# A change to a kernel

A Trainium2 kernel in raw Bass. Each change is traced through the code before it is run; then its result is given, and at the end why.

## The inputs

From the reference program:

~~~python
kernel_name = 'mk_macaron_d1_jaxref_r8_57b42b'
~~~

The reference program's inputs, by name, type and shape:

~~~text
L0_attn_x: float32 [32, 256, 128]
L0_attn_W_qk: float32 [128, 256]
L0_attn_b_qk: float32 [256]
L0_attn_W_v: float32 [128, 256]
L0_attn_b_v: float32 [256]
L0_attn_W_g: float32 [128, 256]
L0_attn_b_g: float32 [256]
L0_attn_W_o: float32 [256, 128]
L0_attn_b_o: float32 [128]
L0_ffn_Wfc_s: float32 [128, 512]
L0_ffn_bfc_s: float32 [512]
L0_ffn_Wproj_s: float32 [512, 128]
L0_ffn_bproj_s: float32 [128]
L0_ffn_Wr: float32 [128, 8]
L0_ffn_Wfc: float32 [8, 128, 512]
L0_ffn_bfc: float32 [8, 512]
L0_ffn_Wproj: float32 [8, 512, 128]
L0_ffn_bproj: float32 [8, 128]
~~~

## The kernel

This version passes the check below. Parts that the changes do not touch are left out, as marked.

~~~python
from contextlib import ExitStack
import numpy as np
import concourse.bass as bass
from concourse import mybir
F32 = mybir.dt.float32
F32R = mybir.dt.float32r
U32 = mybir.dt.uint32
I32 = mybir.dt.int32
ALU = mybir.AluOpType
ACT = mybir.ActivationFunctionType
AX = mybir.AxisListType
ds = bass.ds
P = 128
SEQ = 256
HEADS, KD, VD = 16, 8, 16
VB = HEADS * VD
HID = 512
NE = 8
EX = NE + 1
JOB = 512
SUB = JOB // P
CH = HID // P
TOKENS = 32 * SEQ
MOST = TOKENS // JOB
HALF_JOBS = MOST + NE - 1
JOBS = 2 * HALF_JOBS
LN_EPS = 1e-5
RMS_EPS = float(np.finfo(np.float32).eps)
DENOM_LO, DENOM_HI = 1.0, 50000.0
# ... lines 30 to 36 stand in the diff
C_LOWER = C_IOTA + NE
C_FULL = C_LOWER + NE * NE
C_JOB = C_FULL + MOST
C_SAME = C_JOB + HALF_JOBS
C_END = C_SAME + 2 * P
def ffn_phase(nc, m, name, load, store):
    tiles = m["tokens"] // JOB
# ... lines 44 to 47 left out
    with ctx:
        def sb(n, shape, dt=F32):
            return ctx.enter_context(nc.sbuf_tensor(f"{name}_{n}", shape, dt))
        def pb(n, cols=512):
            return ctx.enter_context(nc.psum_tensor(f"{name}_{n}", [P, cols], F32))
        def sem(n):
            return ctx.enter_context(nc.semaphore(f"{name}_{n}"))
        x, w_hi, w_lo, const = m["x"], m["w_hi"], m["w_lo"], m["const"]
        ident, before = const[:, C_ID:C_ID + P], const[:, C_BEFORE:C_BEFORE + P]
# ... lines 57 to 72 left out
        ones = sb("ones", [P, P])
# ... lines 74 to 94 left out
        y_ps, t_ps, b_ps = pb("y"), pb("t"), pb("b")
        r_ps = pb("r", 1024)
        loaded_x = [sem(f"loaded_x{i}") for i in range(3)]
        loaded_small, loaded_const = sem("loaded_small"), sem("loaded_const")
        loaded_w = [sem(f"loaded_w{e}") for e in range(EX)] if load else None
        w_hi_done, w_lo_done = sem("w_hi_done"), sem("w_lo_done")
        cleared, stored, preset = sem("cleared"), sem("stored"), sem("preset")
        stats_step, var_eps, rstd_done, xn_done = sem("stats_step"), sem("var_eps"), sem("rstd_done"), sem("xn_done")
        xn_turned, xf_done, logits_done = sem("xn_turned"), sem("xf_done"), sem("logits_done")
        route, gap_done, egap_done, gate_step = sem("route"), sem("gap_done"), sem("egap_done"), sem("gate_step")
# ... lines 105 to 110 left out
        rows_done, y_stored, x_updated = sem("rows_done"), sem("y_stored"), sem("x_updated")
# ... lines 112 to 116 left out
        STATS = 2 * SUB
        block = ctx.enter_context(nc.Block())
        def first(t):
            return isinstance(t, int) and t == 0
# ... lines 121 to 123 left out
        def _(sp):
# ... lines 125 to 144 left out
            def load_job(t, half=None):
                if not first(t):
                    sp.wait_ge(x_turned, t)
                src = rows_of(m["x_slots"], t, half) if half is not None else xn[:, ds(SUB * t, SUB), :]
# ... lines 149 to 168 left out
        def _(pe):
            def route_turn(t):
# ... lines 171 to 174 left out
                for j in range(SUB):
                    last = pe.transpose(bank[:, j * P:(j + 1) * P], xn[:, SUB * t + j, :], ident)
                last.then_inc(xn_turned, 1)
            def route_logits(t):
                pe.wait_ge(xf_done, t + 1)
                for j in range(SUB):
                    last = pe.matmul(r_ps[:, (SUB * t + j) * NE:(SUB * t + j + 1) * NE], xf[t % 2][:, j * P:(j + 1) * P], wr[:],
                                     start=True, stop=True)
                last.then_inc(logits_done, 1)
            def place():
                pe.wait_ge(route, ROUTE)
                for e in range(NE):
                    last = pe.matmul(t_ps[:, e:e + 1], chosen[:, e, :], ones[:, 0:1], start=True, stop=True)
# ... lines 188 to 197 left out
            def turn(t):
                pe.wait_ge(x_loaded, 16 * (t + 1))
                for j in range(SUB):
                    last = pe.transpose(t_ps[:, j * P:(j + 1) * P], xj[:, j, :], ident)
                last.then_inc(x_turned, 1)
# ... lines 203 to 293 left out
            def take_x(t):
                act.wait_ge(x_turned, t + 1)
                if not first(t):
                    act.wait_ge(up_done, CH * t)
                act.activation(x_hi[:], t_ps[:], ACT.Copy).then_inc(x_hi_done, 1)
# ... lines 299 to 375 left out
        def _(dve):
# ... lines 377 to 424 left out
            def place():
# ... lines 426 to 463 left out
                wide = [P, NE, blocks]
                for half in range(2):
                    cols = slice(half * blocks, (half + 1) * blocks)
# ... lines 467 to 475 left out
            def split_x(t):
                dve.wait_ge(x_hi_done, t + 1)
                dve.tensor_tensor(x_lo[:], t_ps[:], x_hi[:].bitcast(F32), ALU.subtract).then_inc(x_lo_done, 1)
# ... lines 479 to 493 left out
            def update(t):
                dve.wait_ge(y_turned, t + 1)
                rows = x[:, ds(SUB * t, SUB), :].rearrange("p j c -> p (j c)")
                dve.scalar_tensor_tensor(rows, b_ps[:], 0.5, rows, ALU.mult, ALU.add).then_inc(x_updated, 1)
# ... lines 498 to 549 left out
            dve.tensor_scalar(egap1[:], egap[:], 2.0, 2.0, ALU.mult, ALU.add).then_inc(gate_step, 1)
            dve.wait_ge(gate_step, 1)
            dve.reciprocal(gate[:, 0, :], egap1[:]).then_inc(gate_step, 1)
            dve.wait_ge(gate_step, 2)
            dve.tensor_tensor(gate[:, 1, :], gate[:, 0, :], egap[:], ALU.mult).then_inc(gate_step, 1)
            dve.wait_ge(gate_step, 3)
            dve.wait_ge(x_updated, tiles)
# ... lines 557 to 561 left out
        def _(pool):
            pool.wait_ge(preset, 1)
            for t in range(tiles):
                pool.wait_ge(stats_step, STATS * (t + 1))
# ... lines 566 to 571 left out
                pool.tensor_tensor(rstd[t % 2][:], veps[:], half_neg[:], ALU.pow).then_inc(rstd_done, 1)
# ... lines 573 to 584 left out
            pool.tensor_tensor(egap[:], euler[:], gap[:], ALU.pow).then_inc(egap_done, 1)
# ... lines 586 to 598 left out
def retention_phase(nc, m):
    seqs = m["tokens"] // SEQ
    TB = SEQ // P
    ctx = ExitStack()
    with ctx:
        def sb(n, shape, dt=F32):
            return ctx.enter_context(nc.sbuf_tensor(f"ret_{n}", shape, dt))
        def pb(n, shape):
            return ctx.enter_context(nc.psum_tensor(f"ret_{n}", shape, F32))
        def sem(n):
            return ctx.enter_context(nc.semaphore(f"ret_{n}"))
        x, const = m["x"], m["const"]
        ident = const[:, C_ID:C_ID + P]
        mask = sb("mask", [P, CAUSAL])
        decay = sb("decay", [P, 2, SEQ])
        wqk_hi = sb("wqk_hi", [P, 2 * P], F32R)
        wqk_lo = sb("wqk_lo", [P, 2 * P], F32R)
        wvg_hi = sb("wvg_hi", [P, 2 * VB], F32R)
        wvg_lo = sb("wvg_lo", [P, 2 * VB], F32R)
        wo = sb("wo", [P, VB // P, P])
        bqk = sb("bqk", [P, 2])
        bvg = sb("bvg", [P, 2 * VB])
        bo = sb("bo", [P, P])
        f = sb("f", [P, 2, SEQ])
        parts = sb("parts", [P, 2, 2, SEQ], F32R)
# ... lines 624 to 632 stand in the diff
        x_lo = [sb(f"x_lo{i}", [P, SEQ], F32R) for i in range(2)]
        stats = sb("stats", [P, TB, 6])
        mv = sb("mv", [P, TB, 2])
        veps = sb("veps", [P, TB])
        rstd = sb("rstd", [P, TB])
# ... lines 638 to 652 stand in the diff
        p_ps = pb("p", [P, 2, SEQ])
        loaded = sem("loaded")
        split_hi, split_lo, preset = sem("split_hi"), sem("split_lo"), sem("preset")
        stats_step, var_eps, rstd_done, xn_done = sem("stats_step"), sem("var_eps"), sem("rstd_done"), sem("xn_done")
        bias_added = sem("bias_added")
        xn_turned, x_hi_done, x_lo_done = sem("xn_turned"), sem("x_hi_done"), sem("x_lo_done")
        qk_projected, v_projected, g_projected = sem("qk_projected"), sem("v_projected"), sem("g_projected")
        f_done, hi_done, lo_done = sem("f_done"), sem("hi_done"), sem("lo_done")
        qk_spread, qk_loaded = sem("qk_spread"), sem("qk_loaded")
        v_done, g_done = sem("v_done"), sem("g_done")
        scored, mask_done, mixed = sem("scored"), sem("mask_done"), sem("mixed")
        abs_done, summed = sem("abs_done"), sem("summed")
        sums_taken, sums_turned = sem("sums_taken"), sem("sums_turned")
# ... lines 666 to 672 stand in the diff
        def after(b, n):
            return not isinstance(b, int) or b > n
        def before_end(b, n):
            return not isinstance(b, int) or b < seqs - n
        @block.sync
        def _(sp):
            for dst, src in ((w_qk, m["w_qk_dram"]), (w_vg, m["w_vg_dram"]), (bqk[:], m["b_qk_dram"]),
                             (decay[:].rearrange("p k t -> p (k t)"), m["decay_dram"]),
                             (bvg[:], m["b_vg_dram"].partition_broadcast(P)), (mask[:], m["mask_dram"]),
                             (wo[:], m["w_o_dram"]), (bo[:], m["b_o_dram"].partition_broadcast(P))):
                sp.dma_start(dst, src).then_inc(loaded, 16)
            def spread(b, par):
# ... lines 685 to 687 left out
                for copy in range(4):
                    src = parts[:].bitcast(F32).rearrange("p k h t -> p (k h) t")
                    of_q, of_k = copy // 2, 2 + copy % 2
                    sp.dma_start(m["qk_copies"][:, copy], src[:, of_q:of_k + 1:of_k - of_q, :]).then_inc(qk_spread, 16)
                sp.wait_ge(qk_spread, 64 * (b + 1))
                if after(b, 1):
                    sp.wait_ge(scored, PAIRS * (b - 1))
                sp.dma_start(qk[par][:].bitcast(F32).rearrange("p g k t -> p g (k t)"), m["qk_rows"]).then_inc(qk_loaded, 16)
            for b in range(seqs):
                spread(b, b % 2)
        @block.tensor
        def _(pe):
# ... lines 700 to 706 stand in the diff
                    last = pe.transpose(p_ps[:, 0, j * P:(j + 1) * P], xn[:, j, :], ident)
                last.then_inc(xn_turned, 1)
            def project_qk(b, par):
                pe.wait_ge(x_lo_done, b + 1)
                for k in range(2):
                    cols = slice(k * P, (k + 1) * P)
                    pe.matmul(p_ps[:, k, :], wqk_hi[:, cols], x_hi[par][:], start=True, stop=False)
                    pe.matmul(p_ps[:, k, :], wqk_hi[:, cols], x_lo[par][:], start=False, stop=False)
                    last = pe.matmul(p_ps[:, k, :], wqk_lo[:, cols], x_hi[par][:], start=False, stop=True)
                last.then_inc(qk_projected, 1)
            def project_rows(par, cols, done):
                for j in range(TB):
                    hi, lo = (part[par][:, j * P:(j + 1) * P] for part in (x_hi, x_lo))
                    pe.matmul(p_ps[:, j, :], hi, wvg_hi[:, cols], start=True, stop=False)
                    pe.matmul(p_ps[:, j, :], hi, wvg_lo[:, cols], start=False, stop=False)
# ... lines 722 to 782 stand in the diff
                                            r_turned[:, k * SEQ + j * P:k * SEQ + (j + 1) * P], ident)
                last.then_inc(r_back, 1)
            def turn_sums(b):
                pe.wait_ge(sums_taken, b + 1)
                pe.wait_ge(square_done, b + 1)
# ... lines 788 to 799 stand in the diff
                for j in range(TB):
                    for k in range(VB // P):
                        last = pe.matmul(t_ps[:, j * P:(j + 1) * P], gated_t[:, k * SEQ + j * P:k * SEQ + (j + 1) * P],
                                         wo[:, k, :], start=(k == 0), stop=(k == VB // P - 1))
                last.then_inc(out_done, 1)
            def sequence(b, par):
                for p in range(PAIRS):
                    if p < PAIRS - 1:
# ... lines 808 to 864 stand in the diff
            def take_x(b, par):
                act.wait_ge(xn_turned, b + 1)
                act.activation(x_hi[par][:], p_ps[:, 0, :], ACT.Copy).then_inc(x_hi_done, 1)
            def round_qk(b):
                act.wait_ge(f_done, b + 1)
# ... lines 870 to 941 stand in the diff
            def prep_stats(b):
                if not first(b):
                    dve.wait_ge(rstd_done, b)
# ... lines 945 to 947 left out
                dve.wait_ge(stats_step, STATS * b + TB)
# ... lines 949 to 951 left out
            def prep_normalise(b):
                dve.wait_ge(rstd_done, b + 1)
                dve.wait_ge(stats_step, STATS * (b + 1))
                if not first(b):
                    dve.wait_ge(xn_turned, b)
                for j in range(TB):
                    dve.tensor_scalar(xn[:, j, :], x[:, ds(TB * b + j, 1), :].squeeze(1), mv[:, j, 0:1],
                                      rstd[:, j:j + 1], ALU.subtract, ALU.mult).then_inc(xn_done, 1)
            def split_x(b, par):
                dve.wait_ge(x_hi_done, b + 1)
                dve.tensor_tensor(x_lo[par][:], p_ps[:, 0, :], x_hi[par][:].bitcast(F32), ALU.subtract).then_inc(x_lo_done, 1)
            def fold_decay(b):
                dve.wait_ge(qk_projected, b + 1)
                if not first(b):
                    dve.wait_ge(lo_done, b)
                for k in range(2):
                    last = dve.scalar_tensor_tensor(f[:, k, :], p_ps[:, k, :], bqk[:, k:k + 1], decay[:, k, :], ALU.add, ALU.mult)
                last.then_inc(f_done, 1)
            def split_qk(b):
                dve.wait_ge(hi_done, b + 1)
                dve.tensor_tensor(parts[:, :, 1, :], f[:], parts[:, :, 0, :].bitcast(F32), ALU.subtract).then_inc(lo_done, 1)
            def take_v(b, par):
                dve.wait_ge(v_projected, b + 1)
                if after(b, 1):
                    dve.wait_ge(mixed, 2 * (b - 1))
                pairs = "p (q i d) -> p q i d"
                for j in range(TB):
                    last = dve.tensor_tensor(v[par][:, j, :, 0:3:2, :], p_ps[:, j, :].rearrange(pairs, q=PAIRS, i=2),
                                             bvg[:, 0:VB].rearrange(pairs, q=PAIRS, i=2), ALU.add)
                last.then_inc(v_done, 1)
            def take_g(b, par):
                dve.wait_ge(g_projected, b + 1)
                if after(b, 1):
                    dve.wait_ge(r_gated, b - 1)
                dve.tensor_tensor(gates[par][:], p_ps[:], bvg[:, VB:2 * VB].unsqueeze(1).to_broadcast([P, TB, VB]), ALU.add)\
                   .then_inc(g_done, 1)
            def apply_mask(b, p):
# ... lines 989 to 1003 stand in the diff
                dve.scalar_tensor_tensor(denom[:], denom[:], RMS_EPS, denom[:], ALU.mult, ALU.mult).then_inc(norm_step, 1)
            def norm_power(b):
                base = NORM * b
                dve.wait_ge(norm_step, base + 2)
                dve.wait_ge(square_done, b + 1)
                if not first(b):
                    dve.wait_ge(norm_applied, b)
# ... lines 1011 to 1023 stand in the diff
                dve.wait_ge(out_done, b + 1)
                dve.wait_ge(bias_added, b + 1)
                rows = x[:, ds(TB * b, TB), :].rearrange("p j c -> p (j c)")
                dve.tensor_tensor(rows, t_ps[:, 0:SEQ], rows, ALU.add).then_inc(x_updated, 1)
            def sequence(b, par):
# ... lines 1029 to 1066 stand in the diff
                dve.wait_ge(split_hi, k + 1)
                dve.tensor_tensor(lo[:], src, hi[:].bitcast(F32), ALU.subtract).then_inc(split_lo, 1)
            dve.wait_ge(split_lo, 2)
            split_x(0, 0)
# ... lines 1071 to 1092 stand in the diff
            def prep_rstd(b):
                pool.wait_ge(stats_step, STATS * (b + 1))
                if not first(b):
                    pool.wait_ge(xn_done, TB * b)
                pool.tensor_tensor(veps[:], mv[:, :, 1], eps[:], ALU.add).then_inc(var_eps, 1)
                pool.wait_ge(var_eps, b + 1)
                pool.tensor_tensor(rstd[:], veps[:], half_neg[:], ALU.pow).then_inc(rstd_done, 1)
            def add_bias(b):
                pool.wait_ge(xn_done, TB * (b + 1))
                rows = x[:, ds(TB * b, TB), :]
                pool.tensor_tensor(rows, rows, bo[:].unsqueeze(1).to_broadcast([P, TB, P]), ALU.add).then_inc(bias_added, 1)
# ... lines 1104 to 1116 stand in the diff
            prep_rstd(0)
# ... lines 1118 to 1131 stand in the diff
    ctx = ExitStack()
    with ctx:
        def sb(n, shape, dt=F32):
            return ctx.enter_context(nc.sbuf_tensor(n, shape, dt))
        m = {
# ... lines 1137 to 1151 left out
            "mask_dram": mask, "decay_dram": decay,
            "qk_copies": qk_copies.rearrange("(r c) (k t) -> r c k t", c=4, k=2), "qk_rows": qk_copies.rearrange("(g p) n -> p g n", p=P),
            "w_qk_dram": w_qk, "b_qk_dram": b_qk, "w_vg_dram": w_vg, "b_vg_dram": b_vg,
            "w_o_dram": w_o.rearrange("(k p) n -> p k n", p=P), "b_o_dram": b_o,
        }
        ffn_phase(nc, m, "ffn1", load=True, store=False)
        retention_phase(nc, m)
        ffn_phase(nc, m, "ffn2", load=False, store=True)
def causal_mask():
    tri = np.triu(np.ones((P, P)))
    return np.concatenate([tri, tri, np.ones((P, P))], axis=1).astype(np.float32)
def decay_factors():
    gamma = (1.0 - 2.0 ** (-5.0 - np.arange(HEADS)))[:, None]
    at = np.arange(SEQ)[None, :]
    scale = np.sqrt((1.0 - gamma ** (at + 1)) / (1.0 - gamma))
    both = np.stack([gamma ** (at - P) / scale, gamma ** (P - at)], axis=1)
    return np.repeat(both, KD, axis=0).reshape(P, 2 * SEQ).astype(np.float32)
def constants():
    c = np.zeros((P, C_END), np.float32)
    c[:, C_ID:C_ID + P] = np.eye(P)
    c[:, C_BEFORE:C_BEFORE + P] = np.triu(np.ones((P, P)), 1)
    c[:, C_IOTA:C_IOTA + NE] = np.arange(NE) - NE
    c[:, C_LOWER:C_LOWER + NE * NE] = np.tril(np.ones((NE, NE)), -1).reshape(-1)
    c[:, C_FULL:C_FULL + MOST] = JOB * np.arange(MOST)
    c[:, C_JOB:C_JOB + HALF_JOBS] = np.arange(HALF_JOBS)
    half = np.arange(P) // (P // 2)
# ... lines 1178 to 1180 left out
def kernel(L0_attn_x, L0_attn_W_qk, L0_attn_b_qk, L0_attn_W_v, L0_attn_b_v, L0_attn_W_g, L0_attn_b_g,
# ... lines 1182 to 1186 left out
    arrays = {
# ... lines 1188 to 1202 left out
        "biases": np.concatenate([np.concatenate([np.reshape(L0_ffn_bfc_s, (1, CH, P)), np.reshape(L0_ffn_bfc, (NE, CH, P))]),
                                  np.concatenate([np.reshape(L0_ffn_bproj_s, (1, 1, P)), np.reshape(L0_ffn_bproj, (NE, 1, P))])],
                                 axis=1).transpose(2, 0, 1),
# ... lines 1206 to 1219 left out
~~~

## The check

Each version is built for the chip and then run in the instruction-level simulator with its race detector on. The run must end, and the outputs must be finite and agree with the reference within bounds. A version can fail by a data race, a semaphore race, a deadlock, NaN or inf, wrong values, a read of memory that it has not written, or a refusal by the build. The simulator fills memory that was never written with NaN and refuses most reads of bytes that still belong to an earlier tile.

## Change 1, to the kernel above

~~~diff
--- before.py
+++ after.py
@@ -30,7 +30,7 @@
 UP_RING, G_RING = 3, 16
 PAIRS = HEADS // 2
 QT = 4
-S_RING, A_RING = 2, 4
+QUADS, A_RING = HEADS // 4, 2
 ROUTE = 15
 CAUSAL = 3 * P
 C_ID, C_BEFORE, C_IOTA = 0, P, 2 * P
@@ -624,9 +624,9 @@
         qk = [sb(f"qk{i}", [P, QT, 2, SEQ], F32R) for i in range(2)]
         v = [sb(f"v{i}", [P, TB, PAIRS, 3, VD]) for i in range(2)]
         gates = [sb(f"gates{i}", [P, TB, VB]) for i in range(2)]
-        masked = [sb(f"masked{i}", [P, 2, CAUSAL]) for i in range(PAIRS)]
-        absed = [sb(f"absed{i}", [P, 2, CAUSAL]) for i in range(A_RING)]
-        pick = sb("pick", [P, 32 + HEADS // 4 - 1])
+        masked = [sb(f"masked{i}", [P, 4, CAUSAL]) for i in range(QUADS)]
+        absed = [sb(f"absed{i}", [P, 4, CAUSAL]) for i in range(A_RING)]
+        pick = sb("pick", [P, 32 + QUADS - 1])
         sums = sb("sums", [P, SEQ])
         xn = sb("xn", [P, TB, P])
         x_hi = [sb(f"x_hi{i}", [P, SEQ], F32R) for i in range(2)]
@@ -638,15 +638,16 @@
         eps = sb("eps", [P, TB])
         carrier = sb("carrier", [P, 1])
         half_neg = sb("half_neg", [P, TB])
+        power = sb("power", [P, TB * HEADS])
         r_turned = sb("r_turned", [P, TB * VB])
-        r_sb = sb("r_sb", [P, TB * VB])
+        r_sb = [sb(f"r_sb{i}", [P, TB * VB]) for i in range(2)]
         square = sb("square", [P, TB * VB])
         denom = sb("denom", [P, TB * HEADS])
         ssum = sb("ssum", [P, TB * HEADS])
         gated_t = square
         staged = masked[0][:].rearrange("p i c -> p (i c)")
         w_qk, w_vg = staged[:, 0:2 * P], staged[:, 2 * P:2 * P + 2 * VB]
-        s_ps = pb("s", [P, S_RING, 2, 512])
+        s_ps = pb("s", [P, 2, 2, 512])
         r_ps = pb("r", [P, TB * VB])
         a_ps = pb("a", [P, 512])
         t_ps = pb("t", [P, 512])
@@ -666,7 +667,7 @@
         r_evicted, r_back, r_taken, square_done = sem("r_evicted"), sem("r_back"), sem("r_taken"), sem("square_done")
         norm_step, root_done, r_gated, norm_applied = sem("norm_step"), sem("root_done"), sem("r_gated"), sem("norm_applied")
         gated_turned, gated_t_done, out_done, x_updated = sem("gated_turned"), sem("gated_t_done"), sem("out_done"), sem("x_updated")
-        STATS, NORM = 2 * TB, 5
+        STATS, NORM = 2 * TB, 4
         block = ctx.enter_context(nc.Block())
         def first(b):
             return isinstance(b, int) and b == 0
@@ -700,7 +701,7 @@
             def turn(b):
                 pe.wait_ge(xn_done, TB * (b + 1))
                 if isinstance(b, int) and b == 1:
-                    pe.wait_ge(v_done, 1)
+                    pe.wait_ge(g_done, 1)
                 elif not first(b):
                     pe.wait_ge(g_done, b - 1)
                 for j in range(TB):
@@ -722,61 +723,64 @@
                     last = pe.matmul(p_ps[:, j, :], lo, wvg_hi[:, cols], start=False, stop=True)
                 last.then_inc(done, 1)
             def project_v(b, par):
-                pe.wait_ge(f_done, b + 1)
+                if first(b):
+                    pe.wait_ge(f_done, 1)
+                elif before_end(b, 1):
+                    pe.wait_ge(f_done, b + 2)
+                else:
+                    pe.wait_ge(g_done, b)
                 project_rows(par, slice(0, VB), v_projected)
             def project_g(b, par):
-                if before_end(b, 1):
-                    pe.wait_ge(v_done, b + 2)
-                else:
-                    pe.wait_ge(g_done, b)
+                pe.wait_ge(v_done, b + 1)
                 project_rows(par, slice(VB, 2 * VB), g_projected)
             def scores(b, par, p):
                 if p == 0:
                     pe.wait_ge(qk_loaded, 16 * (b + 1))
-                if not first(b) or p >= S_RING:
-                    pe.wait_ge(mask_done, PAIRS * b + p - S_RING + 1)
+                if not first(b) or p >= 2:
+                    pe.wait_ge(mask_done, PAIRS * b + p - 1)
                 for block_of_k in (1, 0):
                     for i in range(2):
                         g, j = (2 * p + i) // 4, (2 * p + i) % 4
                         rows = slice(32 * j, 32 * j + 32)
                         q, k = qk[par][rows, g, 0, block_of_k * P:SEQ], qk[par][rows, g, 1, block_of_k * P:(block_of_k + 1) * P]
-                        out = s_ps[:, p % S_RING, i, P:SEQ] if block_of_k else s_ps[:, p % S_RING, i, SEQ:2 * SEQ]
+                        out = s_ps[:, p % 2, i, P:SEQ] if block_of_k else s_ps[:, p % 2, i, SEQ:2 * SEQ]
                         last = pe.matmul(out, k, q, start=True, stop=True)
                 last.then_inc(scored, 1)
-            def mix(b, par, half):
-                pe.wait_ge(mask_done, PAIRS * b + 4 * half + 4)
-                if half == 0:
-                    pe.wait_ge(v_done, b + 1)
-                    if not first(b):
-                        pe.wait_ge(r_evicted, b)
+            def mix(b, par, half, i):
+                if i == 0:
+                    pe.wait_ge(mask_done, PAIRS * b + 4 * half + 4)
+                    if half == 0:
+                        pe.wait_ge(v_done, b + 1)
+                        if not first(b):
+                            pe.wait_ge(r_evicted, b)
                 base = half * SEQ
-                for i in range(2):
-                    for j in range(TB):
-                        for quarter in range(4):
-                            p = 4 * half + quarter
-                            rows = slice(32 * quarter, 32 * quarter + 32)
-                            values = v[par][:, j, p, i:i + 2, :].rearrange("p a d -> p (a d)")
-                            src = masked[p][:, i, 0:P] if j else masked[p][:, i, P:3 * P]
-                            last = pe.matmul(r_ps[rows, base + j * P:base + SEQ], values, src,
-                                             start=(i == 0 and j == 0), stop=(i == 1 and j == 1))
-                last.then_inc(mixed, 1)
+                for j in range(TB):
+                    for quarter in range(4):
+                        p = 4 * half + quarter
+                        rows = slice(32 * quarter, 32 * quarter + 32)
+                        values = v[par][:, j, p, i:i + 2, :].rearrange("p a d -> p (a d)")
+                        scores_of = masked[p // 2][:, 2 * (p % 2) + i, :]
+                        src = scores_of[:, 0:P] if j else scores_of[:, P:3 * P]
+                        last = pe.matmul(r_ps[rows, base + j * P:base + SEQ], values, src,
+                                         start=(i == 0 and j == 0), stop=(i == 1 and j == 1))
+                if i == 1:
+                    last.then_inc(mixed, 1)
             def add_up(b, r):
-                pe.wait_ge(abs_done, PAIRS * b + 2 * r + 2)
+                pe.wait_ge(abs_done, QUADS * b + r + 1)
                 if r == 0 and not first(b):
                     pe.wait_ge(sums_taken, b)
-                one = pick[:, HEADS // 4 - 1 - r:HEADS // 4 - 1 - r + 32]
+                one = pick[:, QUADS - 1 - r:QUADS - 1 - r + 32]
                 for j in range(TB):
                     for quarter in range(4):
                         rows = slice(32 * quarter, 32 * quarter + 32)
-                        src = absed[(2 * r + quarter // 2) % A_RING]
                         cols = slice(0, P) if j else slice(P, CAUSAL)
-                        last = pe.matmul(a_ps[rows, j * P:SEQ], one, src[:, quarter % 2, cols],
-                                         start=(r == 0 and j == 0), stop=(r == HEADS // 4 - 1 and j == 1))
+                        last = pe.matmul(a_ps[rows, j * P:SEQ], one, absed[r % A_RING][:, quarter, cols],
+                                         start=(r == 0 and j == 0), stop=(r == QUADS - 1 and j == 1))
                 last.then_inc(summed, 1)
             def turn_r(b):
                 pe.wait_ge(r_evicted, b + 1)
-                if not first(b):
-                    pe.wait_ge(x_updated, b)
+                if after(b, 1):
+                    pe.wait_ge(x_updated, b - 1)
                 for j in range(TB):
                     for k in range(VB // P):
                         last = pe.transpose(t_ps[:, j * VB + k * P:j * VB + (k + 1) * P],
@@ -788,12 +792,16 @@
                 for j in range(TB):
                     last = pe.transpose(t_ps[:, j * P:(j + 1) * P], sums[:, j * P:(j + 1) * P], ident)
                 last.then_inc(sums_turned, 1)
-            def turn_gated(b):
+            def turn_gated(b, par):
                 pe.wait_ge(norm_applied, b + 1)
+                if before_end(b, 1):
+                    pe.wait_ge(norm_step, NORM * (b + 1) + 1)
+                else:
+                    pe.wait_ge(x_updated, b)
                 for j in range(TB):
                     for k in range(VB // P):
                         last = pe.transpose(t_ps[:, k * SEQ + j * P:k * SEQ + (j + 1) * P],
-                                            r_sb[:, j * VB + k * P:j * VB + (k + 1) * P], ident)
+                                            r_sb[par][:, j * VB + k * P:j * VB + (k + 1) * P], ident)
                 last.then_inc(gated_turned, 1)
             def project_out(b):
                 pe.wait_ge(gated_t_done, b + 1)
@@ -808,57 +816,67 @@
                         scores(b, par, p + 1)
                     elif before_end(b, 1):
                         scores(b + 1, 1 - par, 0)
+                    if p == 0:
+                        if not first(b):
+                            add_up(b - 1, 2)
+                        if after(b, 2):
+                            turn_gated(b - 3, 1 - par)
                     if p == 1:
-                        if before_end(b, 1):
-                            project_qk(b + 1, 1 - par)
+                        if before_end(b, 2):
+                            turn(b + 2)
                         if not first(b):
-                            mix(b - 1, 1 - par, 1)
-                    if p == 2:
+                            mix(b - 1, 1 - par, 1, 0)
+                    if p == 2 and not first(b):
+                        mix(b - 1, 1 - par, 1, 1)
+                        add_up(b - 1, 3)
+                    if p == 3:
+                        if after(b, 2):
+                            project_out(b - 3)
+                        if before_end(b, 2):
+                            project_qk(b + 2, par)
+                    if p == 4:
+                        add_up(b, 0)
                         if not first(b):
-                            add_up(b - 1, 3)
-                        if after(b, 1):
-                            turn_gated(b - 2)
-                    if p == 3:
-                        if after(b, 1):
-                            project_out(b - 2)
+                            turn_r(b - 1)
+                    if p == 5:
                         if before_end(b, 1):
                             project_v(b + 1, 1 - par)
-                    if p == 4:
-                        add_up(b, 0)
-                    if p == 5:
-                        if not first(b):
-                            turn_r(b - 1)
-                        mix(b, par, 0)
+                        add_up(b, 1)
                     if p == 6:
-                        add_up(b, 1)
-                        project_g(b, par)
+                        mix(b, par, 0, 0)
                         if not first(b):
                             turn_sums(b - 1)
                     if p == 7:
-                        add_up(b, 2)
-                        if before_end(b, 2):
-                            turn(b + 2)
+                        mix(b, par, 0, 1)
+                        if before_end(b, 1):
+                            project_g(b + 1, 1 - par)
             pe.wait_ge(preset, 3)
             pe.wait_ge(split_lo, 2)
             turn(0)
             project_qk(0, 0)
             project_v(0, 0)
+            project_g(0, 0)
             turn(1)
+            project_qk(1, 1)
             scores(0, 0, 0)
-            sequence(0, 0)
-            sequence(1, 1)
-            with pe.Fori(1, seqs // 2 - 1) as two:
+            for b in range(4):
+                sequence(b, b % 2)
+            with pe.Fori(2, seqs // 2 - 2) as two:
                 sequence(2 * two, 0)
                 sequence(2 * two + 1, 1)
-            sequence(seqs - 2, 0)
-            sequence(seqs - 1, 1)
-            mix(seqs - 1, 1, 1)
+            for b in range(seqs - 4, seqs):
+                sequence(b, b % 2)
+            add_up(seqs - 1, 2)
+            turn_gated(seqs - 3, 1)
+            mix(seqs - 1, 1, 1, 0)
+            mix(seqs - 1, 1, 1, 1)
             add_up(seqs - 1, 3)
-            turn_gated(seqs - 2)
-            project_out(seqs - 2)
+            project_out(seqs - 3)
             turn_r(seqs - 1)
             turn_sums(seqs - 1)
-            turn_gated(seqs - 1)
+            turn_gated(seqs - 2, 0)
+            project_out(seqs - 2)
+            turn_gated(seqs - 1, 1)
             project_out(seqs - 1)
         @block.scalar
         def _(act):
@@ -870,72 +888,77 @@
                 if not first(b):
                     act.wait_ge(qk_spread, 64 * b)
                 act.activation(parts[:, :, 0, :], f[:], ACT.Copy).then_inc(hi_done, 1)
-            def magnitudes(b, p):
-                act.wait_ge(mask_done, PAIRS * b + p + 1)
-                quads = HEADS // 4 * b + p // 2 - A_RING // 2 + 1
-                if not first(b) or p >= A_RING:
-                    act.wait_ge(summed, quads)
-                act.activation(absed[p % A_RING][:], masked[p][:], ACT.Abs).then_inc(abs_done, 1)
+            def magnitudes(b, q):
+                act.wait_ge(mask_done, PAIRS * b + 2 * q + 2)
+                if not first(b) or q >= A_RING:
+                    act.wait_ge(summed, QUADS * b + q - A_RING + 1)
+                act.activation(absed[q % A_RING][:], masked[q][:], ACT.Abs).then_inc(abs_done, 1)
             def evict_r(b):
                 act.wait_ge(mixed, 2 * (b + 1))
                 if not first(b):
                     act.wait_ge(r_back, b)
                 act.activation(r_turned[:], r_ps[:], ACT.Copy).then_inc(r_evicted, 1)
-            def take_r(b):
+            def take_r(b, par):
                 act.wait_ge(r_back, b + 1)
-                if not first(b):
-                    act.wait_ge(gated_turned, b)
-                act.activation(r_sb[:], t_ps[:], ACT.Copy).then_inc(r_taken, 1)
-                if not first(b):
-                    act.wait_ge(out_done, b)
+                if after(b, 1):
+                    act.wait_ge(gated_turned, b - 1)
+                act.activation(r_sb[par][:], t_ps[:], ACT.Copy).then_inc(r_taken, 1)
+                if after(b, 1):
+                    act.wait_ge(out_done, b - 1)
                 act.activation(square[:], t_ps[:], ACT.Square).then_inc(square_done, 1)
             def take_sums(b):
-                act.wait_ge(summed, HEADS // 4 * (b + 1))
+                act.wait_ge(summed, QUADS * (b + 1))
                 if not first(b):
                     act.wait_ge(sums_turned, b)
                 act.activation(sums[:], a_ps[:, 0:SEQ], ACT.Copy).then_inc(sums_taken, 1)
             def take_gated(b):
                 act.wait_ge(gated_turned, b + 1)
+                if before_end(b, 1):
+                    act.wait_ge(norm_step, NORM * (b + 1) + 3)
                 act.activation(gated_t[:], t_ps[:], ACT.Copy).then_inc(gated_t_done, 1)
-            def root(b):
-                act.wait_ge(norm_step, NORM * b + 4)
-                act.activation(ssum[:], ssum[:], ACT.Sqrt).then_inc(root_done, 1)
             def sequence(b, par):
                 for p in range(PAIRS):
                     if p == 0:
-                        if before_end(b, 1):
-                            take_x(b + 1, 1 - par)
-                        if after(b, 1):
-                            root(b - 2)
-                    if p == 2 and before_end(b, 1):
-                        round_qk(b + 1)
-                    if p == 3 and after(b, 1):
-                        take_gated(b - 2)
-                    if p == 6 and not first(b):
-                        take_r(b - 1)
-                    magnitudes(b, p)
+                        if not first(b):
+                            magnitudes(b - 1, 3)
+                        if after(b, 2):
+                            take_gated(b - 3)
+                    if p == 1:
+                        if before_end(b, 2):
+                            take_x(b + 2, par)
+                        magnitudes(b, 0)
                     if p == 2 and not first(b):
                         evict_r(b - 1)
-                    if p == 3 and not first(b):
-                        take_sums(b - 1)
+                    if p == 3:
+                        if not first(b):
+                            take_sums(b - 1)
+                        magnitudes(b, 1)
+                    if p == 4:
+                        if before_end(b, 2):
+                            round_qk(b + 2)
+                        if not first(b):
+                            take_r(b - 1, 1 - par)
+                    if p == 5:
+                        magnitudes(b, 2)
             act.wait_ge(loaded, 128)
             act.activation(wqk_hi[:], w_qk, ACT.Copy).then_inc(split_hi, 1)
             act.activation(wvg_hi[:], w_vg, ACT.Copy).then_inc(split_hi, 1)
-            take_x(0, 0)
-            round_qk(0)
-            sequence(0, 0)
-            sequence(1, 1)
-            with act.Fori(1, seqs // 2 - 1) as two:
+            for b in range(2):
+                take_x(b, b)
+                round_qk(b)
+            for b in range(4):
+                sequence(b, b % 2)
+            with act.Fori(2, seqs // 2 - 2) as two:
                 sequence(2 * two, 0)
                 sequence(2 * two + 1, 1)
-            sequence(seqs - 2, 0)
-            sequence(seqs - 1, 1)
-            root(seqs - 2)
+            for b in range(seqs - 4, seqs):
+                sequence(b, b % 2)
+            magnitudes(seqs - 1, 3)
+            take_gated(seqs - 3)
             evict_r(seqs - 1)
+            take_sums(seqs - 1)
+            take_r(seqs - 1, 1)
             take_gated(seqs - 2)
-            take_sums(seqs - 1)
-            take_r(seqs - 1)
-            root(seqs - 1)
             take_gated(seqs - 1)
         @block.vector
         def _(dve):
@@ -989,15 +1012,16 @@
                 dve.wait_ge(scored, PAIRS * b + p + 1)
                 if not first(b):
                     dve.wait_ge(mixed, 2 * (b - 1) + p // 4 + 1)
-                    dve.wait_ge(abs_done, PAIRS * (b - 1) + p + 1)
-                dve.tensor_tensor(masked[p][:], s_ps[:, p % S_RING, :, P:4 * P],
+                    dve.wait_ge(abs_done, QUADS * (b - 1) + p // 2 + 1)
+                heads = slice(2 * (p % 2), 2 * (p % 2) + 2)
+                dve.tensor_tensor(masked[p // 2][:, heads, :], s_ps[:, p % 2, :, P:4 * P],
                                   mask[:].unsqueeze(1).to_broadcast([P, 2, CAUSAL]), ALU.mult).then_inc(mask_done, 1)
             def norm_denominator(b):
                 base = NORM * b
                 dve.wait_ge(sums_turned, b + 1)
                 if not first(b):
                     dve.wait_ge(norm_step, base)
-                taken = t_ps[:, 0:SEQ].rearrange("p (j i k) -> p j i k", j=TB, k=32)[:, :, :, 0:HEADS // 4]
+                taken = t_ps[:, 0:SEQ].rearrange("p (j i k) -> p j i k", j=TB, k=32)[:, :, :, 0:QUADS]
                 dve.tensor_scalar(denom[:].rearrange("p (j k i) -> p j i k", j=TB, i=4), taken, DENOM_LO, DENOM_HI,
                                   ALU.max, ALU.min).then_inc(norm_step, 1)
                 dve.wait_ge(norm_step, base + 1)
@@ -1011,13 +1035,10 @@
                 dve.tensor_reduce(ssum[:], square[:].rearrange("p (h d) -> p h d", d=VD), AX.X, ALU.add).then_inc(norm_step, 1)
                 dve.wait_ge(norm_step, base + 3)
                 dve.scalar_tensor_tensor(ssum[:], ssum[:], 1.0 / VD, denom[:], ALU.mult, ALU.add).then_inc(norm_step, 1)
-            def norm_scale(b):
+            def norm_apply(b, par):
+                wide = r_sb[par][:].rearrange("p (h d) -> p h d", d=VD)
+                dve.wait_ge(r_gated, b + 1)
                 dve.wait_ge(root_done, b + 1)
-                dve.reciprocal(ssum[:], ssum[:]).then_inc(norm_step, 1)
-            def norm_apply(b):
-                wide = r_sb[:].rearrange("p (h d) -> p h d", d=VD)
-                dve.wait_ge(r_gated, b + 1)
-                dve.wait_ge(norm_step, NORM * (b + 1))
                 dve.tensor_tensor(wide, wide, ssum[:].unsqueeze(2).to_broadcast([P, TB * HEADS, VD]), ALU.mult)\
                    .then_inc(norm_applied, 1)
             def update(b):
@@ -1029,38 +1050,37 @@
                 for p in range(PAIRS):
                     apply_mask(b, p)
                     if p == 0:
-                        if before_end(b, 1):
-                            split_x(b + 1, 1 - par)
-                    if p == 1:
-                        if before_end(b, 1):
-                            fold_decay(b + 1)
+                        if not first(b):
+                            take_g(b, par)
+                        if before_end(b, 2):
+                            prep_normalise(b + 2)
+                    if p == 2 and before_end(b, 2):
+                        split_x(b + 2, par)
+                    if p == 3:
+                        if after(b, 2):
+                            update(b - 3)
+                        if before_end(b, 3):
+                            prep_stats(b + 3)
+                    if p == 4 and before_end(b, 2):
+                        fold_decay(b + 2)
+                    if p == 5:
                         if after(b, 1):
-                            norm_scale(b - 2)
-                            norm_apply(b - 2)
-                    if p == 2:
-                        if before_end(b, 1):
-                            split_qk(b + 1)
+                            norm_apply(b - 2, par)
                         if before_end(b, 2):
-                            prep_stats(b + 2)
-                    if p == 4:
-                        if before_end(b, 1):
-                            take_v(b + 1, 1 - par)
-                        if after(b, 1):
-                            update(b - 2)
-                    if p == 5 and before_end(b, 2):
-                        prep_normalise(b + 2)
-                    if p == 6:
-                        take_g(b, par)
+                            split_qk(b + 2)
+                    if p == 6 and before_end(b, 1):
+                        take_v(b + 1, 1 - par)
                     if p == 7 and not first(b):
                         norm_denominator(b - 1)
                         norm_power(b - 1)
             dve.memset(half_neg[:], -0.5)
+            dve.memset(power[:], -0.5)
             dve.memset(eps[:], LN_EPS).then_inc(preset, 1)
             for i in range(2):
                 dve.memset(v[i][:, :, :, 1, :], 0.0)
             dve.memset(pick[:], 0.0).then_inc(preset, 1)
             dve.wait_ge(preset, 2)
-            dve.memset(pick[:, HEADS // 4 - 1:HEADS // 4], 1.0).then_inc(preset, 1)
+            dve.memset(pick[:, QUADS - 1:QUADS], 1.0).then_inc(preset, 1)
             prep_stats(0)
             prep_normalise(0)
             for k, (lo, src, hi) in enumerate(((wqk_lo, w_qk, wqk_hi), (wvg_lo, w_vg, wvg_hi))):
@@ -1071,22 +1091,26 @@
             fold_decay(0)
             split_qk(0)
             take_v(0, 0)
+            take_g(0, 0)
             prep_stats(1)
             prep_normalise(1)
-            sequence(0, 0)
-            sequence(1, 1)
-            with dve.Fori(1, seqs // 2 - 1) as two:
+            split_x(1, 1)
+            fold_decay(1)
+            split_qk(1)
+            prep_stats(2)
+            for b in range(4):
+                sequence(b, b % 2)
+            with dve.Fori(2, seqs // 2 - 2) as two:
                 sequence(2 * two, 0)
                 sequence(2 * two + 1, 1)
-            sequence(seqs - 2, 0)
-            sequence(seqs - 1, 1)
-            norm_scale(seqs - 2)
-            norm_apply(seqs - 2)
-            update(seqs - 2)
+            for b in range(seqs - 4, seqs):
+                sequence(b, b % 2)
+            update(seqs - 3)
+            norm_apply(seqs - 2, 0)
             norm_denominator(seqs - 1)
             norm_power(seqs - 1)
-            norm_scale(seqs - 1)
-            norm_apply(seqs - 1)
+            update(seqs - 2)
+            norm_apply(seqs - 1, 1)
             update(seqs - 1)
         @block.gpsimd
         def _(pool):
@@ -1104,13 +1128,18 @@
             def apply_gates(b, par):
                 pool.wait_ge(r_taken, b + 1)
                 pool.wait_ge(g_done, b + 1)
-                flat = r_sb[:].rearrange("p (j c) -> p j c", j=TB)
+                flat = r_sb[par][:].rearrange("p (j c) -> p j c", j=TB)
                 pool.tensor_tensor(flat, flat, gates[par][:], ALU.mult).then_inc(r_gated, 1)
+            def root(b):
+                pool.wait_ge(norm_step, NORM * (b + 1))
+                pool.tensor_tensor(ssum[:], ssum[:], power[:], ALU.pow).then_inc(root_done, 1)
             def sequence(b, par):
-                if before_end(b, 1):
-                    add_bias(b + 1)
+                if after(b, 1):
+                    root(b - 2)
                 if before_end(b, 2):
-                    prep_rstd(b + 2)
+                    add_bias(b + 2)
+                if before_end(b, 3):
+                    prep_rstd(b + 3)
                 if not first(b):
                     apply_gates(b - 1, 1 - par)
             pool.wait_ge(preset, 3)
@@ -1118,14 +1147,18 @@
             pool.wait_ge(loaded, 128)
             add_bias(0)
             prep_rstd(1)
-            sequence(0, 0)
-            sequence(1, 1)
-            with pool.Fori(1, seqs // 2 - 1) as two:
+            add_bias(1)
+            prep_rstd(2)
+            for b in range(4):
+                sequence(b, b % 2)
+            with pool.Fori(2, seqs // 2 - 2) as two:
                 sequence(2 * two, 0)
                 sequence(2 * two + 1, 1)
-            sequence(seqs - 2, 0)
-            sequence(seqs - 1, 1)
+            for b in range(seqs - 4, seqs):
+                sequence(b, b % 2)
+            root(seqs - 2)
             apply_gates(seqs - 1, 1)
+            root(seqs - 1)
 def build(nc, x, const, mask, decay, w_qk, b_qk, w_vg, b_vg, w_o, b_o, wfc_s, wproj_s, wr, wfc, wproj, biases,
           x_slots, y_slots, qk_copies, out):
     tokens = x.shape[0]
~~~

### Trace

1. Hunks in order.
 - Constants: `QUADS` = 4, `A_RING` = 2, and `S_RING` goes.
 - Buffers: `masked` becomes 4 × [P,4,384], `absed` 2 × [P,4,384]; `power` is new; `r_sb` is doubled; `s_ps` keeps its shape.
 - `NORM` 5→4.
 - PE: new waits in `turn`, `project_v`, `project_g`, `turn_r`, `turn_gated`; `mix` split by `i`; `add_up` by quads; new schedule, with `turn` and `project_qk` two sequences ahead and outputs three behind.
 - ACT: `magnitudes` by quad, `root` gone, new order.
 - DVE: `apply_mask` by quad, `norm_scale` gone, new order.
 - Pool: `root` by `pow`, lookahead of three.
 - Loops: 4 peeled at each end, `Fori(2, 14)` with seqs = 32.

2. Space and shapes. `masked` was 8×768×4 = 24576 bytes and is 4×1536×4 = 24576. `absed` stays 12288. `r_sb` adds 2048 bytes and `power` 128, which is small. PSUM is s 4 banks plus r, a, t, p: 8. `staged` needs 768 of 1536 columns, and fits.

3. Head indexing. Pair p, head i goes to `masked[p // 2][:, 2*(p%2)+i]`. `mix` reads the same place. `add_up` reads `absed[r%2][:, quarter]`, where quarter = 2*(pair%2)+i, matching the old `(2r+quarter//2, quarter%2)`. The indexing agrees.

4. Who protects `p_ps`? In sequence b: `turn(b+2)` at p1, `project_qk(b+2)` p3, `project_v(b+1)` p5, `project_g(b+1)` p7.
 - `turn(b+2)` waits `g_done` ≥ b+1, the read by `take_g(b)`.
 - `project_qk` waits `x_lo_done`; `project_v(c)` waits `f_done` ≥ c+2 = b+3, which is `fold_decay(b+2)`; for c = 31 it waits `g_done` ≥ 31, `take_g(30)`.
 - `project_g` waits `v_done` ≥ c+1.

5. Early exception: `project_qk(1)` stands in the prologue, and `turn(2)` waits only `g_done` ≥ 1. Can it overwrite what `fold_decay(1)` reads? It also waits `xn_done` ≥ 6, from `prep_normalise(2)` in DVE sequence 0. Before it, `split_qk(1)` waits `hi_done` ≥ 2, and `round_qk(1)` waited `f_done` ≥ 2. The read is finished, so the chain closes.

6. `x_hi[par]`: `take_x(b+2)` overwrites what `project_g(b)` read in sequence b-1. It waits `xn_turned`, from a `turn` later on PE; the Trainium skill states that matmuls complete in program order. Closed.

7. `t_ps` in sequence b: `turn_gated(b-3)`, `project_out(b-3)`, `turn_r(b-1)`, `turn_sums(b-1)`.
 - `turn_gated(c)` waits `norm_step` ≥ 4(c+1)+1, the tensor_scalar of `norm_denominator(c+1)`, the last reader.
 - `project_out` waits `gated_t_done`.
 - `turn_r(b-1)` waits `x_updated` ≥ b-2, so `update(b-3)` has read.
 - `turn_sums` waits `square_done`, after both reads of `take_r`.

 With b = 2, `turn_r(1)` has no `x_updated` wait. The last reader is `norm_denominator(0)`. PE has passed `scores(2,5)`, waiting `mask_done` ≥ 20, a mask after sequence 1's tail; DVE there waited `norm_step` ≥ 1. Ordered.

8. `square`, which is also `gated_t`. `take_gated(c)` waits `norm_step` ≥ 4(c+1)+3, so the reduce of c+1 has read it. `take_r(c)` waits `out_done` ≥ c-1, so `project_out(c-2)` has read it. For `take_r(1)`, ACT first passes `magnitudes(2,0)`, waiting `mask_done` ≥ 18, after DVE's own wait for `norm_step` base+3 of sequence 0. `take_gated(31)` waits `gated_turned` ≥ 32, which follows `project_out(30)` on PE.

9. `r_sb` parity: `take_r(b-1, 1-par)`, `apply_gates(b-1, 1-par)`, `norm_apply(b-2, par)`, `turn_gated(b-3, 1-par)` all match their sequence. `take_r(c)` waits `gated_turned` ≥ c-1, the turn of c-2. `take_g(b)` waits `r_gated` ≥ b-1, so its `gates` slot is free.

10. `norm_step`. Two increments in `norm_denominator`, two in `norm_power`: 4 = `NORM`. `root(c)` waits 4(c+1), `norm_apply` waits `root_done`, and the next `norm_power` waits `norm_applied`. `power` is set before `eps`'s `preset` increment, as is `half_neg`; DVE then waits `preset` 2 before the third increment, and Pool waits 3. Power -0.5 is the former root and reciprocal; denom ≥ 1 keeps the base positive. All operands are SBUF, and `pow` on Pool is already in use.

11. `mix` splitting. Does another `start` in the bank of `r_ps` fall between i = 0 and i = 1? At p1–p2 and p6–p7 only other banks are written between. Each `start` covers its 256 columns before the narrower j = 1 matmuls, and quarters lie in separate quadrants. The accumulation survives. `mix(b,0,0)` waits `r_evicted` ≥ b; `mixed` still rises once per half.

12. Rings. `magnitudes(b,q)` waits `summed` ≥ 4b+q-1: for b = 4, q = 0 that is 15, `add_up(3,2)`, at PE p0 of sequence 4, whose `abs_done` 15 came from ACT sequence 3 p5. `magnitudes(4,1)` needs 16, `add_up(3,3)` at p2, fed by ACT p0. `apply_mask(4,6)` needs `abs_done` ≥ 16, from the same p0. `apply_mask(4,4)` needs `mixed` ≥ 8, PE p2, where `scores(4,3)` needs only mask 1. No cycle.

13. A middle trip, b = 4, for the rest. DVE p0 `prep_normalise(6)` needs `prep_rstd(6)`, in Pool's trip 3, fed by `prep_stats(6)` in DVE trip 3 p3. ACT p1 `take_x(6)` needs PE p1. `split_x(6)` p2 precedes `project_qk(6)` p3, `fold_decay(6)` p4, `project_v(5)` p5. ACT `round_qk(6)` needs `qk_spread` ≥ 384, SP's copies of 5; the load wait inside `spread(4)` is `scored` ≥ 24, already met. Lines 685–687 are left out. `take_r(3)` p4 needs `turn_r(3)` and `project_out(1)`, both issued by PE p4. `take_v(5)` needs `mixed` ≥ 8. It advances.

14. Prologue: `project_g(0)`, `take_g(0)`, `turn(1)`, `take_x(1)`, `split_x(1)`, `project_qk(1)`, `fold_decay(1)`, `round_qk(1)`, `split_qk(1)` each wait on an earlier one; `round_qk(1)` needs only SP's spread of 0. Pool's `prep_rstd(2)` needs `prep_stats(2)`, last in the DVE prologue, which needs `rstd_done` 2.

15. Tail. `turn_gated(29)` needs `norm_step` 121 and `norm_applied` 30, both in DVE trip 31. `project_out(29)` → `update(29)` → `turn_r(31)` (`x_updated` 30) → `take_r(31)` (`out_done` 30) → `turn_sums(31)` → `norm_denominator(31)` → `turn_gated(30)` (125). `take_gated(30)` needs 127, from `norm_power(31)`, which needs `norm_applied` 31 and `square_done` 32. `project_out(30)` → `update(30)` → `turn_gated(31)`; `root(31)` precedes `norm_apply(31)`. It drains.

16. Weighing: no fault was found. The riskiest new access is `turn(2)` writing `p_ps` after the early `project_qk(1)`; `pe.wait_ge(xn_done, TB * (b + 1))`, with `split_qk(1)`'s `hi_done` wait behind it, closes it. Next is `gated_t` over `square`, closed by the `norm_step` +3 wait. The forecast is a pass, with remaining doubt in the unprinted lines.

Verdict before the run: it passes the check (chance of passing: 86 in 100).

### Result

The version passed the check. It also gave the right result on a Trainium2 chip.

## Why change 1 passed

A near version failed with a data race:

~~~text
PsumBankConflict: PSUM bank conflict (core 0): PE WRITE(ret_d0) and the earlier PE WRITE(ret_d0) both use PSUM bank 0, partitions 0-31, and nothing orders them: the earlier instruction is PE instruction #2167 and engine PE is only synchronized with PE instructions through #2160. PSUM collision: two Tensor Engine matmuls from different row tiles (stationary operands at SBUF partitions 0 and 32, tiling mode 32x128) write the same PSUM bank quadrant (partitions 0-127 and 0-127) without ordering. The PE array runs different row tiles of one tiling mode concurrently; on trn2 this is NRT error 1004 (PSUM_COLLISION) at 4 or more fp32 columns per matmul and silently wrong sums at 1-2 columns.
[cut]
~~~

From that version to this one (the hunks that bear on the fault; 7 others are left out):

~~~diff
--- before.py
+++ after.py
@@ -648,6 +648,5 @@
         staged = masked[0][:].rearrange("p i c -> p (i c)")
         w_qk, w_vg = staged[:, 0:2 * P], staged[:, 2 * P:2 * P + 2 * VB]
-        d_ps = [pb(f"d{i}", [P, 2, 2 * P]) for i in range(2)]
-        o_ps = [pb(f"o{i}", [P, 4, P]) for i in range(2)]
+        s_ps = pb("s", [P, 2, 2, 512])
         r_ps = pb("r", [P, TB * VB])
         a_ps = pb("a", [P, 512])
@@ -740,16 +739,10 @@
                 if not first(b) or p >= 2:
                     pe.wait_ge(mask_done, PAIRS * b + p - 1)
-                if p % 2 == 0 and (not first(b) or p >= 4):
-                    pe.wait_ge(off_done, QUADS * b + p // 2 - 1)
-                diagonal, off = d_ps[p % 2], o_ps[p // 2 % 2]
-                for s0, t0 in ((P, P), (0, 0), (0, P)):
+                for block_of_k in (1, 0):
                     for i in range(2):
                         g, j = (2 * p + i) // 4, (2 * p + i) % 4
                         rows = slice(32 * j, 32 * j + 32)
-                        q, k = qk[par][rows, g, 0, t0:t0 + P], qk[par][rows, g, 1, s0:s0 + P]
-                        if s0 == t0:
-                            out = diagonal[:, i, P - s0:2 * P - s0]
-                        else:
-                            out = off[:, j, :]
+                        q, k = qk[par][rows, g, 0, block_of_k * P:SEQ], qk[par][rows, g, 1, block_of_k * P:(block_of_k + 1) * P]
+                        out = s_ps[:, p % 2, i, P:SEQ] if block_of_k else s_ps[:, p % 2, i, SEQ:2 * SEQ]
                         last = pe.matmul(out, k, q, start=True, stop=True)
                 last.then_inc(scored, 1)
~~~

The near version broke in `scores`. Each head's operands sit at `rows = slice(32 * j, 32 * j + 32)`, so heads i = 0 and 1 of a pair are different row tiles of the PE array. The message gives the deciding rule, and the Trainium skill's PSUM page agrees: different row tiles of one tiling mode run concurrently and must not write one PSUM bank quadrant unordered.

Here `out = s_ps[:, p % 2, i, P:SEQ] if block_of_k else s_ps[:, p % 2, i, SEQ:2 * SEQ]` gives each head 512 fp32, one 2 KiB bank. The two writes of one head share a row tile. Pair p reuses the banks of pair p - 2 only after `pe.wait_ge(mask_done, PAIRS * b + p - 1)`, once pair p - 2 is masked.

The near version put both heads in `d_ps[p % 2]`, [P, 2, 256] fp32, one bank, through `diagonal[:, i, P - s0:2 * P - s0]`. Its message names `ret_d0` and row tiles 0 and 32, which fits heads i = 0 and 1 of an even pair, where j is 0 and 1 whatever g is. `off[:, j, :]` packed four row tiles into one bank as well; the printed part of the message does not name it.

The trace in hindsight. The forecast was right. The numbers of steps 2 to 15 recount correctly: 24576 bytes for `masked` in step 2, `mask_done` 20 in step 7, `summed` 15 and 16 in step 12, 121 to 127 in step 15.

The row-tile hazard was never tested. Step 2 counted four banks for `s_ps` without asking which row tile writes which, and step 16 ranked `turn(2)` as riskiest instead. Step 12 touched the `mask_done` wait only for deadlock.

The result settles the doubt on unprinted lines, such as 685–687 in step 13, for this run.

To carry over. When a change repacks the PSUM outputs of matmuls whose operands start at different 32-partition rows, check that no two row tiles of one tiling mode write one PSUM bank quadrant, or that a wait or an explicit drain orders the writes. Adding up banks does not show this.
